# A change to a kernel

A Trainium2 kernel in raw Bass. Each change is traced through the code before it is run; then its result is given, and at the end why.

## The inputs

From the reference program:

~~~python
kernel_name = 'mk_sandwich_d2_jaxref_r8_330f76'
~~~

The reference program's inputs, by name, type and shape:

~~~text
L0_attn_hidden_states: float32 [8, 256, 256]
L0_attn_W_qkv: float32 [8192, 256]
L0_attn_W_z: float32 [4096, 256]
L0_attn_W_a: float32 [32, 256]
L0_attn_W_b: float32 [32, 256]
L0_attn_conv_w: float32 [8192, 4]
L0_attn_A_log: float32 [32]
L0_attn_dt_bias: float32 [32]
L0_attn_norm_w: float32 [128]
L0_attn_W_out: float32 [256, 4096]
L0_ffn_gate_w: float32 [16, 256]
L0_ffn_w_gate: float32 [16, 256, 176]
L0_ffn_w_up: float32 [16, 256, 176]
L0_ffn_w_down: float32 [16, 176, 256]
L0_ffn_sw_gate: float32 [256, 352]
L0_ffn_sw_up: float32 [256, 352]
L0_ffn_sw_down: float32 [352, 256]
L1_attn_Wq: float32 [256, 2048]
L1_attn_Wk: float32 [256, 512]
L1_attn_Wv: float32 [256, 512]
L1_attn_Wo: float32 [2048, 256]
L1_attn_pol_dir: float32 [16]
L1_attn_pol_WA: float32 [256, 32]
L1_attn_pol_WB: float32 [256, 32]
L1_attn_pol_gate: float32 [16]
L1_attn_gtp_gamma: float32 [16]
L1_ffn_lut: float32 [16]
L1_ffn_gate_idx: int32 [688, 256]
L1_ffn_up_idx: int32 [688, 256]
L1_ffn_down_idx: int32 [256, 688]
~~~

## The kernel

This version passes the check below. Parts that the changes do not touch are left out, as marked.

~~~python
from contextlib import ExitStack
import numpy as np
import concourse.bass as bass
from concourse import mybir
ALU = mybir.AluOpType
ACT = mybir.ActivationFunctionType
AX = mybir.AxisListType
F32 = mybir.dt.float32
I32 = mybir.dt.int32
U32 = mybir.dt.uint32
P = 128
B, S, H = 8, 256, 256
TOK = B * S
NT = TOK // P
KT = H // P
# ... lines 16 to 18 left out
NF = 4
# ... lines 20 to 22 left out
def wait(eng, sem, value):
    if isinstance(value, int) and value <= 0:
        return
    eng.wait_ge(sem, value)
# ... lines 27 to 80 left out
def normalise(nc, c, tag, src, first=False, last=None):
    with ExitStack() as stack:
# ... lines 83 to 151 left out
        if last is None:
# ... lines 153 to 164 left out
            def _(act):
                for u in range(NT // 2):
                    act.wait_ge(turned, u + 1)
                    nc.scalar.activation(c.xnT[:, :, u * S:(u + 1) * S],
# ... lines 169 to 172 left out
def delta_gates(nc, c, w_ab, a_log, dt_bias, g_dram):
    with ExitStack() as stack:
# ... lines 175 to 204 left out
        def _(pe):
            pe.wait_ge(loaded, 48)
            for t in range(NT):
                for k in range(KT):
                    ins = nc.tensor.matmul(pab[t // 8][:, t % 8, :], c.xnT[:, k, t * P:(t + 1) * P], wab[:, k, :],
# ... lines 210 to 263 left out
def delta_rule(nc, c, w_qkv, w_z, conv_w, w_out, norm_w, g_dram, steps=STEPS):
    EPS_Q = DELTA_EPS * 4.0 * DK
    with ExitStack() as stack:
        m = Memory(nc, stack)
        wp = m.sb("wp", [P, KT, NF, P])
        wz = m.sb("wz", [P, KT, 2 * P])
        cw = m.sb("cw", [P, HK, NF, TAPS])
# ... lines 271 to 276 left out
        cv = m.sb("cv", [P, NF, S])
        th = m.sb("th", [P, NF, S])
        s2 = m.sb("s2", [P, NF, S])
# ... lines 280 to 297 left out
        cwj = m.sb("cwj", [P, NF, TAPS])
# ... lines 299 to 311 left out
        X0, X1, X2, X3 = (m.ps(f"dx{i}") for i in range(4))
        LV = [m.ps("dLVA"), m.ps("dLVB")]
        TL = [m.ps("dTLA"), m.ps("dTLB")]
        names = ("w_loaded wz_loaded wo_loaded misc_loaded xb_loaded grow_loaded "
                 "qkv_done z_done ssum_done vt_done gram_done s1_done tr_done s64_done r64_done "
                 "z0_done a21_done z1_done o_done ogT_done out_done "
                 "tap_done conv_done thqk_done thv_done silu_done sq_done thz_done zs_done ns_done rk_done "
                 "x32_done x32_copied t32_done t32_copied r32_done sc_done kn_done cols_done arg_done dec_done up_done dg_done r1_done t1_done r_done cm_done "
                 "w_done tr_copied s64_copied r64_copied V_done z0_copied v1_done z1_copied oss_done "
                 "orr_done rs_done og_done ogT_copied acc_done halves tmp_done nq_done zeroed powers").split()
        s = {n: m.sem("d_" + n) for n in names}
        inner = stack.enter_context(ExitStack())
        block = inner.enter_context(nc.Block())
        def head(j):
            return j // B
        def seq(j):
# ... lines 328 to 335 stand in the diff
            sp.dma_start(nw[:, :], norm_w).then_inc(s["misc_loaded"], 16)
            def fixed(value):
                return value if isinstance(value, int) else sp.snap(value)
            def load_decays(j):
                h0, t0 = fixed(2 * head(j)), fixed(seq(j) * S)
                wait(sp, s["arg_done"], 2 * j)
                sp.dma_start(grow[:, :, :], g_dram[None, bass.ds(h0, 2), bass.ds(t0, S)]
                             .to_broadcast([P, 2, S])).then_inc(s["grow_loaded"], 16)
            def load_head(g):
                wait(sp, s["qkv_done"], 2 * B * g)
                sp.dma_start(wp[:, :, :, :], w_qkv[g]).then_inc(s["w_loaded"], 16)
            def load_steps(g):
                load_decays(g * B)
                load_decays(g * B + 1)
                wait(sp, s["z_done"], B * g)
                sp.dma_start(wz[:, :, :], w_z[g]).then_inc(s["wz_loaded"], 16)
                load_decays(g * B + 2)
                wait(sp, s["out_done"], B * g)
                sp.dma_start(wo[:, :, :], w_out[g]).then_inc(s["wo_loaded"], 16)
                with sp.Fori(3, B) as b:
                    load_decays(g * B + b)
            load_head(0)
            load_steps(0)
            with sp.Fori(1, steps // B) as g:
                load_head(g)
                load_steps(g)
# ... lines 362 to 379 stand in the diff
                    pe.wait_ge(s["wz_loaded"], 16 * (head(j) + 1))
                    pe.wait_ge(s["xb_loaded"], 16 * (j + 1))
                    wait(pe, s["zs_done"], j)
                ins = mm(X2[:, t * S:(t + 1) * S], xb[:, k, t * P:(t + 1) * P], wz[:, k, :],
                         start=(k == 0), stop=(k == KT - 1))
                if n == 3:
                    ins.then_inc(s["z_done"], 1)
            def square_sums(j):
                pe.wait_ge(s["sq_done"], j + 1)
                pe.wait_ge(s["conv_done"], 12 * j + 6)
                for i in range(2):
                    for t in range(2):
                        ins = mm(X0[:, 2 * i + t:2 * i + t + 1], sq[:, i, t * P:(t + 1) * P], c.ones[:, 0:1],
                                 start=True, stop=True)
                ins.then_inc(s["ssum_done"], 1)
            def turn_v(j):
                pe.wait_ge(s["silu_done"], 2 * (j + 1))
                for t in range(2):
                    for h in range(2):
                        ins = tr(X1[:, (2 * t + h) * P:(2 * t + h + 1) * P], s2[:, 2 + h, t * P:(t + 1) * P],
                                 c.ident[:, :])
                ins.then_inc(s["vt_done"], 1)
            def gram0(j):
                pe.wait_ge(s["silu_done"], 2 * j + 1)
                wait(pe, s["v1_done"], j - 1)
                mm(TL[1][:, :], s2[:, 0, 0:P], s2[:, 0:2, :], start=True, stop=True).then_inc(s["gram_done"], 1)
            def gram1(j):
                wait(pe, s["z1_copied"], j - 1)
                mm(TL[0][:, 0:S], s2[:, 0, P:S], s2[:, 0:2, P:S], start=True, stop=True).then_inc(s["gram_done"], 1)
# ... lines 409 to 413 left out
            def project_out(j, n):
                t, h = n // 2, n % 2
                if n == 0:
                    pe.wait_ge(s["wo_loaded"], 16 * (head(j) + 1))
                    pe.wait_ge(s["ogT_copied"], j + 1)
                ins = mm(X3[:, t * S:(t + 1) * S], ogT[:, 2 * t + h, :], wo[:, h, :],
                         start=(h == 0), stop=(h == 1))
                if n == 3:
                    ins.then_inc(s["out_done"], 1)
            def join(j, u, l, a):
# ... lines 424 to 430 left out
                for i in (2 * a, 2 * a + 1):
                    ins = mm(LV[a][:, (i % 2) * P:(i % 2 + 1) * P], cm[:, l, i, :], T[u][:, i, :],
                             start=True, stop=True)
                ins.then_inc(s["s1_done"], 1)
            def grow_inverse(j, u, l, a):
# ... lines 436 to 438 left out
                for i in (2 * a, 2 * a + 1):
                    o = (i % 2) * P
                    ins = mm(LV[a][:, 2 * P + o:3 * P + o], R[u][:, i, :], W[:, i, :], start=True, stop=True)
                ins.then_inc(s["tr_done"], 1)
            def join32(j, u, a):
                pe.wait_ge(s["tr_copied"], 2 * LEVELS * j + 2 * (LEVELS - 1) + a + 1)
                for i in (2 * a, 2 * a + 1):
                    for r in (0, 64):
                        ins = mm(LV[a][r + 32:r + 64, (i % 2) * 32:(i % 2 + 1) * 32], dg[u][:, i, r + 32:r + 64],
                                 T[u][:, i, r:r + 32], start=True, stop=True)
                ins.then_inc(s["x32_done"], 1)
            def corner32(j, u, a):
                pe.wait_ge(s["x32_copied"], 2 * j + a + 1)
                pe.wait_ge(s["r_done"], 2 * LEVELS * j + 2 * (LEVELS - 1) + a + 1)
                for i in (2 * a, 2 * a + 1):
                    for r in (0, 64):
                        ins = mm(LV[0][r + 32:r + 64, S + i * 32:S + (i + 1) * 32], R[u][:, i, r + 32:r + 64],
                                 x32[:, i, :], start=True, stop=True)
                ins.then_inc(s["t32_done"], 1)
            def join64(j, u, front):
                pe.wait_ge(s["t32_copied"], j + 1)
                if front:
                    pe.wait_ge(s["up_done"], 4 * (j + 2))
                for i in range(4):
                    ins = mm(TL[0][64:P, i * 64:(i + 1) * 64], dg[u][:, i, 64:P], T[u][:, i, 0:64],
                             start=True, stop=True)
                ins.then_inc(s["s64_done"], 1)
            def corner64(j, u):
                pe.wait_ge(s["s64_copied"], j + 1)
                pe.wait_ge(s["r32_done"], 2 * (j + 1))
                for i in range(4):
                    ins = mm(TL[1][0:64, i * 64:(i + 1) * 64], s64[:, i, :], R[u][:, i, 64:P],
                             start=True, stop=True)
                ins.then_inc(s["r64_done"], 1)
            def solve0(j, u):
                pe.wait_ge(s["r64_copied"], j + 1)
                for h in range(2):
                    ins = mm(TL[0][:, h * P:(h + 1) * P], R[u][:, h, :], V[u][:, 0, h, :], start=True, stop=True)
                ins.then_inc(s["z0_done"], 1)
            def carry(j, u):
                pe.wait_ge(s["z0_copied"], j + 1)
                for h in range(2):
                    ins = mm(TL[1][:, h * P:(h + 1) * P], up[u][:, 2, h, :], Z0[:, h, :], start=True, stop=True)
                ins.then_inc(s["a21_done"], 1)
            def solve1(j, u):
                pe.wait_ge(s["v1_done"], j + 1)
                for h in range(2):
                    ins = mm(TL[0][:, h * P:(h + 1) * P], R[u][:, 2 + h, :], V1[:, h, :], start=True, stop=True)
                ins.then_inc(s["z1_done"], 1)
            def output_of_0(j, u):
                wait(pe, s["acc_done"], j)
                for t in range(2):
                    for h in range(2):
                        mm(X3[:, (2 * t + h) * P:(2 * t + h + 1) * P], up[u][:, 4 + 2 * t, h, :], Z0[:, h, :],
                           start=(t == 0 and h == 0), stop=(t == 0), skip_group_check=True)
            def output_of_1(j, u):
                pe.wait_ge(s["z1_copied"], j + 1)
                for h in range(2):
                    ins = mm(X3[:, (2 + h) * P:(3 + h) * P], up[u][:, 3, h, :], Z1[:, h, :],
# ... lines 498 to 507 stand in the diff
                    join(j, u, 0, 0)
                if tail:
                    corner64(j - 1, v)
                if levels:
                    join(j, u, 0, 1)
                if out:
# ... lines 514 to 525 stand in the diff
                    solve0(j - 1, v)
# ... lines 527 to 551 stand in the diff
                    solve1(j - 1, v)
                if levels:
                    grow_inverse(j, u, 2, 1)
                if front:
# ... lines 556 to 561 stand in the diff
                    join(j, u, 3, 1)
                if tail:
                    output_of_0(j - 1, v)
                if levels:
                    grow_inverse(j, u, 3, 0)
                if tail:
                    output_of_1(j - 1, v)
# ... lines 569 to 609 stand in the diff
            def load_taps(j):
                wait(act, s["conv_done"], 12 * j)
                act.wait_ge(s["misc_loaded"], 32)
                f(cwj[:, :, :], cw[:, head(j), :, :], ACT.Copy).then_inc(s["cols_done"], 1)
                act.wait_ge(s["cols_done"], j + 1)
            def load_tokens(j):
                act.dma_start(xb[:, :, :], c.xnT[:, :, bass.ds(seq(j) * S, S)]).then_inc(s["xb_loaded"], 16)
            def tanh_z(j):
                act.wait_ge(s["z_done"], j + 1)
                wait(act, s["zs_done"], j)
                f(thz[:, :, :], X2[:, :].rearrange("p (t n) -> p t n", t=2), ACT.Tanh, scale=0.5)\
                    .then_inc(s["thz_done"], 1)
            def copy_ogT(j):
# ... lines 623 to 625 left out
            def copy_level(j, u, l, a):
                act.wait_ge(s["tr_done"], 2 * (LEVELS * j + l) + a + 1)
                f(T[u][:, 2 * a:2 * a + 2, :], LV[a][:, S:2 * S].rearrange("p (i t) -> p i t", i=2), ACT.Copy)\
                    .then_inc(s["tr_copied"], 1)
# ... lines 630 to 638 left out
            def tanh_qkv(j, n):
                act.wait_ge(s["conv_done"], 12 * j + 6 * n + 6)
                wait(act, s["silu_done"], 2 * j)
                f(th[:, 2 * n:2 * n + 2, :], cv[:, 2 * n:2 * n + 2, :], ACT.Tanh, scale=0.5)\
                    .then_inc(s[("thqk_done", "thv_done")[n]], 1)
            def squares(j):
                act.wait_ge(s["silu_done"], 2 * j + 1)
# ... lines 646 to 655 left out
            def copy_V(j, u):
                act.wait_ge(s["vt_done"], j + 1)
                act.wait_ge(s["kn_done"], j + 1)
                wait(act, s["v1_done"], j - 1)
                wait(act, s["z0_done"], j - 1)
                for t in range(2):
                    f(V[u][:, t, :, :], X1[:, t * S:(t + 1) * S].rearrange("p (h d) -> p h d", h=2), ACT.Copy,
                      scale=kn[:, t:t + 1]).then_inc(s["V_done"], 1)
            def copy_z(j, bank, done, to, copied):
                act.wait_ge(s[done], j + 1)
                f(to[:, :, :], bank[:, 0:S].rearrange("p (h d) -> p h d", h=2), ACT.Copy).then_inc(s[copied], 1)
            def copy64(j):
                act.wait_ge(s["s64_done"], j + 1)
                f(s64[64:P, :, :], TL[0][64:P, 0:S].rearrange("p (i t) -> p i t", i=4), ACT.Copy)\
                    .then_inc(s["s64_copied"], 1)
            def corner64(j, u):
                act.wait_ge(s["r64_done"], j + 1)
                f(R[u][0:64, :, 64:P], TL[1][0:64, 0:S].rearrange("p (i t) -> p i t", i=4), ACT.Copy, scale=-1.0)\
                    .then_inc(s["r64_copied"], 1)
            def output_squares(j):
                act.wait_ge(s["o_done"], j + 1)
                wait(act, s["orr_done"], j)
                for i in range(4):
# ... lines 679 to 703 stand in the diff
                if levels:
                    copy_level(j, u, 2, 0)
                if tail:
                    copy_z(j - 1, TL[0], "z1_done", Z1, "z1_copied")
                if levels:
# ... lines 709 to 744 stand in the diff
            stt = nc.vector.scalar_tensor_tensor
            def seed_inverse(j, u):
                vec.wait_ge(s["up_done"], 4 * (j + 1))
                wait(vec, s["r1_done"], j)
                nc.vector.tensor_tensor(seed[:, :, :], dg[u], c.level[:, 0:1, :].to_broadcast([P, 4, P]), ALU.mult)\
                    .then_inc(s["tmp_done"], 1)
                vec.wait_ge(s["tmp_done"], j + 1)
                wait(vec, s["z1_done"], j - 1)
                nc.vector.tensor_tensor(R[u], seed[:, :, :], c.ident[:, None, :].to_broadcast([P, 4, P]), ALU.add)\
                    .then_inc(s["r1_done"], 1)
                vec.wait_ge(s["r1_done"], j + 1)
                nc.vector.transpose(T[u].rearrange("p i t -> p (i t)"), R[u].rearrange("p i t -> p (i t)"))\
                    .then_inc(s["t1_done"], 1)
            def turn_level(j, u, l, a):
                vec.wait_ge(s["tr_copied"], 2 * (LEVELS * j + l) + a + 1)
                nc.vector.transpose(R[u][:, 2 * a:2 * a + 2, :].rearrange("p i t -> p (i t)"),
                                    T[u][:, 2 * a:2 * a + 2, :].rearrange("p i t -> p (i t)"))\
                    .then_inc(s["r_done"], 1)
# ... lines 763 to 776 left out
            def w_of_level(j, l, a):
                vec.wait_ge(s["s1_done"], 2 * (LEVELS * j + l) + a + 1)
                nc.vector.tensor_tensor(W[:, 2 * a:2 * a + 2, :], c.ident[:, None, :].to_broadcast([P, 2, P]),
                                        LV[a][:, 0:S].rearrange("p (i t) -> p i t", i=2), ALU.subtract)\
                    .then_inc(s["w_done"], 1)
            def accumulate(j):
                vec.wait_ge(s["out_done"], j + 1)
                wait(vec, s["acc_done"], j)
                rows = c.y[:, bass.ds(2 * seq(j), 2), :]
                nc.vector.tensor_tensor(rows, rows, X3[:, :].rearrange("p (t n) -> p t n", t=2), ALU.add)\
                    .then_inc(s["acc_done"], 1)
            def silu_z(j):
                vec.wait_ge(s["thz_done"], j + 1)
                stt(out=zs[:, :, :], in0=thz[:, :, :], scalar=1.0, in1=X2[:, :].rearrange("p (t n) -> p t n", t=2),
                    op0=ALU.add, op1=ALU.mult).then_inc(s["zs_done"], 1)
            def other_tap(j, n):
                bank, shift, i = (X0, X1)[n // 6], n % 6 // 2 + 1, n // 6 * 2 + n % 2
                vec.wait_ge(s["tap_done"], 4 * j + 2 * (n // 6) + 2)
                if n % 6 >= 2:
                    vec.wait_ge(s["conv_done"], 12 * j + n - 1)
                stt(out=cv[:, i, shift:S], in0=bank[:, (i % 2) * S:(i % 2 + 1) * S - shift],
                    scalar=cwj[:, i, TAPS - 1 - shift:TAPS - shift], in1=cv[:, i, shift:S],
                    op0=ALU.mult, op1=ALU.add).then_inc(s["conv_done"], 1)
            def silu_qkv(j, n):
                vec.wait_ge(s[("thqk_done", "thv_done")[n]], j + 1)
                stt(out=s2[:, 2 * n:2 * n + 2, :], in0=th[:, 2 * n:2 * n + 2, :], scalar=1.0,
                    in1=cv[:, 2 * n:2 * n + 2, :], op0=ALU.add, op1=ALU.mult).then_inc(s["silu_done"], 1)
            def columns(j):
                wait(vec, s["sc_done"], j)
                wait(vec, s["dec_done"], 4 * j)
                tiles, heads = bass.ds(2 * seq(j), 2), bass.ds(2 * head(j), 2)
# ... lines 808 to 810 left out
            def norms(j):
# ... lines 812 to 814 left out
                nc.vector.tensor_scalar(ns[:, :], X0[:, 0:4], 4.0 * DELTA_EPS ** 2, None, ALU.max)\
                    .then_inc(s["ns_done"], 1)
                vec.wait_ge(s["ns_done"], j + 1)
# ... lines 818 to 827 left out
            def scale_gram(j, u, tile, h):
# ... lines 829 to 835 left out
                bank, d = (TL[1], dec[:, h, 0:S]) if tile == 0 else (TL[0], dec[:, h, S:3 * P])
                stt(out=to.rearrange("p (x n) t -> p x n t", x=2),
                    in0=bank[:, 0:2 * n * P].rearrange("p (x n t) -> p x n t", x=2, n=n),
                    scalar=sc[:, tile, h:h + 1],
                    in1=d.rearrange("p (n t) -> p n t", n=n)[:, None, :, :].to_broadcast([P, 2, n, P]),
                    op0=ALU.mult, op1=ALU.mult).then_inc(s["up_done"], 1)
            def root_mean_square(j, u):
                vec.wait_ge(s["oss_done"], 4 * (j + 1))
                vec.wait_ge(s["nq_done"], j + 1)
                wait(vec, s["rs_done"], j)
                stt(out=orr[:, :].rearrange("p (t h) -> p t h", t=2), in0=oss[:, :].rearrange("p (t h) -> p t h", t=2),
                    scalar=4.0 / DK, in1=nq[u][:, :, None].to_broadcast([P, 2, 2]),
                    op0=ALU.mult, op1=ALU.add).then_inc(s["orr_done"], 1)
            def q_guard(j, u):
                vec.wait_ge(s["ns_done"], j + 1)
# ... lines 851 to 884 stand in the diff
                    w_of_level(j, 1, 0)
                if front:
                    other_tap(j + 1, 6)
                if levels:
                    w_of_level(j, 1, 1)
                if front:
                    other_tap(j + 1, 7)
                if levels:
                    turn_level(j, u, 1, 0)
                if front:
                    other_tap(j + 1, 8)
                if levels:
                    turn_level(j, u, 1, 1)
                if front:
# ... lines 899 to 910 stand in the diff
                    other_tap(j + 1, 10)
                if levels:
                    turn_level(j, u, 2, 1)
                if front:
                    other_tap(j + 1, 11)
                if out:
                    accumulate(j - 2)
                if levels:
# ... lines 919 to 929 stand in the diff
                    scale_gram(j + 1, v, 0, 0)
                    scale_gram(j + 1, v, 0, 1)
                if levels:
                    turn32(j, u)
                if front:
                    scale_gram(j + 1, v, 1, 0)
                    scale_gram(j + 1, v, 1, 1)
            nc.vector.memset(c.y[:, :, :], 0.0).then_inc(s["zeroed"], 1)
            nc.vector.memset(s64[0:64, :, :], 0.0).then_inc(s["zeroed"], 1)
            vec.wait_ge(s["zeroed"], 2)
            for n in range(12):
                other_tap(0, n)
            columns(0)
            silu_qkv(0, 0)
            silu_qkv(0, 1)
            norms(0)
            q_guard(0, 0)
            for n in range(4):
# ... lines 948 to 957 stand in the diff
            tt = nc.gpsimd.tensor_tensor
            def exponents(j):
                pool.wait_ge(s["grow_loaded"], 16 * (j + 1))
                wait(pool, s["dec_done"], 4 * j)
                tt(arg[:, :, 0:S], grow[:, :, :], c.cut[:, None, :].to_broadcast([P, 2, S]), ALU.add)\
                    .then_inc(s["arg_done"], 1)
                tt(arg[:, :, S:3 * P], grow[:, :, P:S], c.cut[:, None, 0:P].to_broadcast([P, 2, P]), ALU.add)\
                    .then_inc(s["arg_done"], 1)
            def joining_blocks(j, u, levels):
                pool.wait_ge(s["up_done"], 4 * (j + 1))
                for l in levels:
                    wait(pool, s["s1_done"], 2 * LEVELS * (j - 1) + 2 * l + 2)
                    tt(cm[:, l, :, :], dg[u], c.level[:, l + 1:l + 2, :].to_broadcast([P, 4, P]), ALU.mult)\
                        .then_inc(s["cm_done"], 1)
            def key_norm(j):
                pool.wait_ge(s["ns_done"], j + 1)
                wait(pool, s["V_done"], 2 * j)
                tt(kn[:, :], ns[:, 0:2], half[:, 0:2], ALU.pow).then_inc(s["kn_done"], 1)
            def output_scale(j):
                pool.wait_ge(s["orr_done"], j + 1)
                wait(pool, s["og_done"], j)
                tt(rs[:, :], orr[:, :], mhalf[:, :], ALU.pow).then_inc(s["rs_done"], 1)
            nc.gpsimd.memset(half[:, :], 0.5).then_inc(s["powers"], 1)
# ... lines 981 to 987 stand in the diff
                    output_scale(j - 2)
                if levels:
                    joining_blocks(j, u, range(2, LEVELS))
                if front:
                    exponents(j + 1)
                    key_norm(j + 1)
            exponents(0)
# ... lines 995 to 1004 stand in the diff
CH = 512
NCH = TOK // CH
class FeedForward:
    def __init__(self, m, tag, xnT, gate, up, down, inner, y, banks):
        self.tag, self.xnT, self.gate, self.up, self.down, self.y = tag, xnT, gate, up, down, y
        self.tiles = [(i, min(P, inner - i)) for i in range(0, inner, P)]
        self.n = len(self.tiles)
        self.pairs, self.out = [(banks[0], banks[1]), (banks[2], banks[3]), (banks[4], banks[5])], banks[6:8]
        self.th = m.sb(tag + "th", [P, 2, CH])
        self.gated = m.sb(tag + "gated", [P, 2, CH])
        self.hid = m.sb(tag + "hid", [P, self.n, CH])
        self.inner_done, self.tanh_done, self.gated_done, self.hid_done, self.out_done, self.out_copied = (
            m.sem(tag + n) for n in ("inner_done", "tanh_done", "gated_done", "hid_done", "out_done", "out_copied"))
    def tensor(self, nc, pe, c):
        for i, (lo, rows) in enumerate(self.tiles):
            t = c * self.n + i
            wait(pe, self.hid_done, t - 2)
            for w, bank in ((self.gate, self.pairs[i % 3][0]), (self.up, self.pairs[i % 3][1])):
                for k in range(KT):
                    ins = nc.tensor.matmul(bank[0:rows, :], w[:, k, lo:lo + rows],
                                           self.xnT[:, k, bass.ds(c * CH, CH)], start=(k == 0), stop=(k == KT - 1))
# ... lines 1026 to 1035 left out
    def scalar(self, nc, act, c):
# ... lines 1037 to 1042 left out
        for half in range(2):
            act.wait_ge(self.out_done, 2 * c + half + 1)
            nc.scalar.activation(self.y[:, bass.ds(4 * c + 2 * half, 2), :],
# ... lines 1046 to 1065 left out
def experts(nc, c, gate_w, w_gate, w_up, w_down, sw_gate, sw_up, sw_down, rows_dram, out_dram):
    NSLOT = E * CAP
    with ExitStack() as stack:
# ... lines 1069 to 1088 left out
        before = m.sb("before", [P, NT, E])
# ... lines 1090 to 1108 left out
        ff = FeedForward(m, "sh_", c.xnT, sg, su, sd, I_S, c.y, banks)
# ... lines 1110 to 1122 left out
        def _(sp):
# ... lines 1124 to 1134 left out
            def load(e, u):
# ... lines 1136 to 1145 left out
                sp.dma_start(xe[:, u, :], rows_dram[e * CAP:(e + 1) * CAP, :] if isinstance(e, int)
                             else rows_dram[bass.ds(e * CAP, CAP), :]).then_inc(rows_loaded[u], 16)
            load(0, 0)
            load(1, 1)
            with sp.Fori(1, E // 2) as q:
# ... lines 1151 to 1153 left out
        def _(pool):
# ... lines 1155 to 1159 left out
            for t in range(NT):
                for k in range(TOPK):
                    nc.gpsimd.indirect_dma_start(
                        out=rows_dram, out_offset=bass.IndirectOffsetOnAxis(ap=slot_i[:, k, t:t + 1], axis=0),
# ... lines 1164 to 1167 left out
            for t in range(NT):
                for k in range(TOPK):
                    nc.gpsimd.indirect_dma_start(
                        out=got[:, t, k, :], out_offset=None, in_=out_dram,
                        in_offset=bass.IndirectOffsetOnAxis(ap=slot_i[:, k, t:t + 1], axis=0))\
# ... lines 1173 to 1176 left out
        def _(pe):
            mm, tr = nc.tensor.matmul, nc.tensor.transpose
            pe.wait_ge(s["small_loaded"], 16)
            for t in range(NT):
                for k in range(KT):
                    ins = mm(banks[6][:, t * E:(t + 1) * E], c.xnT[:, k, t * P:(t + 1) * P], gw[:, k, :],
# ... lines 1183 to 1185 left out
            mm(banks[6][:, 0:NT * E], c.tri_strict[:, :], mask[:, :, :], start=True, stop=False)
            mm(banks[6][:, 0:NT * E], c.ones[:, :], before[:, :, :], start=False, stop=True)\
# ... lines 1188 to 1194 left out
            def inner(e, u):
# ... lines 1196 to 1198 left out
                for n, w in enumerate((wg, wu)):
                    for i, (lo, rows) in enumerate(((0, P), (P, IR))):
                        for k in range(KT):
                            ins = mm(GU[u][0:rows, (2 * n + i) * P:(2 * n + i + 1) * P], w[:, u, k, lo:lo + rows],
                                     xT[:, u, k, :], start=(k == 0), stop=(k == KT - 1))
                ins.then_inc(s["inner_done"], 1)
            def outer(e, u):
                pe.wait_ge(s["hid_done"], e + 1)
                wait(pe, s["outer_copied"], e - 1)
                mm(EO[u][:, 0:H], hT[:, u, 0, :], wd0[:, u, :], start=True, stop=False)
                mm(EO[u][:, 0:H], hT[0:IR, u, 1, :], wd1[:, u, :], start=False, stop=True)\
# ... lines 1210 to 1227 left out
            with pe.Fori(2, E // 2) as q:
# ... lines 1229 to 1235 left out
        def _(act):
# ... lines 1237 to 1250 left out
            def second(e, u):
# ... lines 1252 to 1254 left out
                to = out_dram[e * CAP:(e + 1) * CAP, :] if isinstance(e, int) else out_dram[bass.ds(e * CAP, CAP), :]
# ... lines 1256 to 1265 left out
            with act.Fori(2, E // 2) as q:
# ... lines 1267 to 1272 left out
        def _(vec):
# ... lines 1274 to 1347 left out
            with vec.Fori(1, E // 2) as q:
# ... lines 1349 to 1375 left out
def attention_bias(nc, c, wa, wb, pol_dir, pol_gate, gtp):
    with ExitStack() as stack:
# ... lines 1378 to 1408 left out
        def _(pe):
            pe.wait_ge(loaded, 80)
            for i in range(2 * NCH):
                wait(pe, copied, i - 3)
                for k in range(KT):
                    ins = nc.tensor.matmul(banks[i % 4][0:RANK, :], wab[:, k, i // NCH, :],
                                           c.xnT[:, k, (i % NCH) * CH:(i % NCH + 1) * CH],
# ... lines 1416 to 1467 left out
def softmax_attention(nc, c, w_att, wo_att, rope):
    with ExitStack() as stack:
# ... lines 1470 to 1493 left out
        def seq(j):
            return j % B
        @block.sync
        def _(sp):
            sp.dma_start(tab[:, :, :], rope).then_inc(s["tab_loaded"], 16)
            def load_tokens(j):
                t0 = seq(j) * S if isinstance(j, int) else sp.snap(seq(j) * S)
                wait(sp, s["projected"], 3 * j - 2)
                sp.dma_start(xs[:, :, :], c.xnT[:, :, bass.ds(t0, S)]).then_inc(s["x_loaded"], 16)
            def load(g):
# ... lines 1504 to 1508 left out
                with sp.Fori(1, B) as b:
                    load_tokens(B * g + b)
            load(0)
            with sp.Fori(1, HKV) as g:
                load(g)
        @block.tensor
        def _(pe):
            mm, tr = nc.tensor.matmul, nc.tensor.transpose
            def project(j):
                pe.wait_ge(s["w_loaded"], 16 * (head(j) + 1))
                pe.wait_ge(s["x_loaded"], 16 * (j + 1))
                wait(pe, s["multiplied"], 9 * j)
                wait(pe, s["v_copied"], j)
                toks = bass.ds(seq(j) * S, S)
                for k in range(KT):
                    mm(KV[:, 0:S], wat[:, k, QG * P:(QG + 1) * P], c.xnT[:, k, toks],
                       start=(k == 0), stop=(k == KT - 1))
                for t in range(2):
                    for k in range(KT):
                        ins = mm(KV[:, S + t * P:S + (t + 1) * P], xs[:, k, t * P:(t + 1) * P],
                                 wat[:, k, (QG + 1) * P:], start=(k == 0), stop=(k == KT - 1))
                ins.then_inc(s["projected"], 1)
                for q in range(QG):
                    for k in range(KT):
                        ins = mm((QA, QB)[q // 2][:, (q % 2) * S:(q % 2 + 1) * S], wat[:, k, q * P:(q + 1) * P],
                                 c.xnT[:, k, toks], start=(k == 0), stop=(k == KT - 1))
                    if q % 2:
                        ins.then_inc(s["projected"], 1)
            def scores(j, h):
                pe.wait_ge(s["turned_qk"], 3 * j + 2 + h // 2)
                wait(pe, s["oT_copied"], 4 * j - 3 + h)
                mm(SH[h][:, 0:P], qk[:, h, 0:P], qk[:, QG, 0:P], start=True, stop=True)
                mm(SH[h][:, P:SC], qk[:, h, P:S], qk[:, QG, :], start=True, stop=True)\
# ... lines 1542 to 1547 left out
            def values(j, h):
                pe.wait_ge(s["pT_copied"], 4 * j + h + 1)
                pe.wait_ge(s["v_copied"], j + 1)
                mm(SH[h][:, 0:S], v[:, 0, :], pT[:, h, 0:S], start=True, stop=False, skip_group_check=True)
                mm(SH[h][:, P:S], v[:, 1, :], pT[:, h, S:SC], start=False, stop=True, skip_group_check=True)\
                    .then_inc(s["pv_done"], 1)
            def out(j, h):
# ... lines 1555 to 1558 left out
                for t in range(2):
                    ins = mm(OUT[:, t * H:(t + 1) * H], oT[:, h, t * P:(t + 1) * P], wot[:, h, :],
# ... lines 1561 to 1563 left out
            def step(j, last=False):
                for h in range(QG):
                    scores(j, h)
                if not last:
                    project(j + 1)
# ... lines 1569 to 1580 left out
            project(0)
            step(0)
            with pe.Fori(1, ASTEPS - 1) as j:
# ... lines 1584 to 1586 left out
        def _(pool):
# ... lines 1588 to 1595 left out
            with pool.Fori(1, ASTEPS) as j:
                turned(j)
        @block.scalar
        def _(act):
# ... lines 1600 to 1635 left out
            with act.Fori(1, ASTEPS - 1) as j:
# ... lines 1637 to 1639 left out
        def _(vec):
            stt, tt, ts = nc.vector.scalar_tensor_tensor, nc.vector.tensor_tensor, nc.vector.tensor_scalar
            def rotate(j):
                for i, (bank, lo, n, o) in enumerate(((KV, QG, 1, 2), (QA, 0, 2, 0), (QB, 2, 2, 0))):
                    vec.wait_ge(s["projected"], 3 * j + i + 1)
                    wait(vec, s["turned_qk"], 3 * j - 2 + i)
                    src = bank[:, 0:n * S].rearrange("p (n t) -> p n t", n=n)
# ... lines 1647 to 1651 left out
            def bias(j):
                for h in range(QG):
                    wait(vec, s["exp_done"], 8 * (j - 1) + 2 * h + 2)
                    n = QG * head(j) + h
                    stt(out=sc[:, h, :], in0=c.mt[:, bass.ds(seq(j), 1), :][:, 0, :], scalar=c.gh[:, bass.ds(n, 1)],
                        in1=c.nb[:, bass.ds(n, 1), :][:, 0, :], op0=ALU.mult, op1=ALU.add).then_inc(s["biased"], 1)
# ... lines 1658 to 1675 left out
            def add_output(j):
                vec.wait_ge(s["out_done"], j + 1)
                wait(vec, s["y_added"], j)
                rows = c.y[:, bass.ds(2 * seq(j), 2), :]
# ... lines 1680 to 1695 left out
            with vec.Fori(1, ASTEPS - 1) as j:
# ... lines 1697 to 1703 left out
def table_feed_forward(nc, c, lut, index):
    with ExitStack() as stack:
# ... lines 1706 to 1716 left out
        ff = FeedForward(m, "tf_", c.xnT, gate, up, down, INNER, c.y, banks)
# ... lines 1718 to 1765 left out
def build(nc, stack, a, out=None, layers=("delta", "experts", "softmax", "ffn"), steps=STEPS):
# ... lines 1767 to 1776 left out
    c.xnT = m.sb("xnT", [P, KT, TOK])
# ... lines 1778 to 1783 left out
    with ExitStack() as layer:
# ... lines 1785 to 1787 left out
        if "delta" in layers:
# ... lines 1789 to 1792 left out
            delta_rule(nc, c, a["w_qkv"], a["w_z"], a["conv_w"], a["w_out"], a["norm_w"], g_dram, steps)
# ... lines 1794 to 1865 left out
~~~

## The check

Each version is built for the chip and then run in the instruction-level simulator with its race detector on. The run must end, and the outputs must be finite and agree with the reference within bounds. A version can fail by a data race, a semaphore race, a deadlock, NaN or inf, wrong values, a read of memory that it has not written, or a refusal by the build. The simulator fills memory that was never written with NaN and refuses most reads of bytes that still belong to an earlier tile.

## Change 1, to the kernel above

~~~diff
--- before.py
+++ after.py
@@ -328,8 +328,8 @@
             return j % B
         def parts(j):
             if not isinstance(j, int):
-                return True, True, True, True
-            return j + 1 < steps, j < steps, 0 <= j - 1 < steps, j >= 2
+                return True, True, True, True, True
+            return j + 2 < steps, j + 1 < steps, j < steps, 0 <= j - 1 < steps, j >= 2
         @block.sync
         def _(sp):
             sp.dma_start(cw[:, :, :, :], conv_w).then_inc(s["misc_loaded"], 16)
@@ -362,18 +362,19 @@
         @block.tensor
         def _(pe):
             mm, tr = nc.tensor.matmul, nc.tensor.transpose
-            def project(j):
+            def project(j, bank, f0):
+                for f in (f0, f0 + 1):
+                    for k in range(KT):
+                        ins = mm(bank[:, (f - f0) * S:(f - f0 + 1) * S], wp[:, k, f, :],
+                                 c.xnT[:, k, bass.ds(seq(j) * S, S)], start=(k == 0), stop=(k == KT - 1))
+                ins.then_inc(s["qkv_done"], 1)
+            def project_kq(j):
                 pe.wait_ge(s["w_loaded"], 16 * (head(j) + 1))
-                for bank, f0 in ((X0, 0), (X1, 2)):
-                    if f0 == 0:
-                        wait(pe, s["ns_done"], j)
-                    else:
-                        wait(pe, s["V_done"], 2 * j)
-                    for f in (f0, f0 + 1):
-                        for k in range(KT):
-                            ins = mm(bank[:, (f - f0) * S:(f - f0 + 1) * S], wp[:, k, f, :],
-                                     c.xnT[:, k, bass.ds(seq(j) * S, S)], start=(k == 0), stop=(k == KT - 1))
-                    ins.then_inc(s["qkv_done"], 1)
+                wait(pe, s["ns_done"], j)
+                project(j, X0, 0)
+            def project_v(j):
+                wait(pe, s["V_done"], 2 * j)
+                project(j, X1, 2)
             def project_z(j, n):
                 t, k = n // KT, n % KT
                 if n == 0:
@@ -498,10 +499,10 @@
                              start=False, stop=True, skip_group_check=True)
                 ins.then_inc(s["o_done"], 1)
             def body(j, u):
-                front, levels, tail, out = parts(j)
+                ahead, front, levels, tail, out = parts(j)
                 v = 1 - u
                 if front:
-                    project(j + 1)
+                    project_v(j + 1)
                 if tail:
                     join64(j - 1, v, levels)
                 if levels:
@@ -514,12 +515,12 @@
                     turn_output(j - 2)
                 if levels:
                     grow_inverse(j, u, 0, 0)
-                if tail:
-                    project_z(j - 1, 0)
+                if out:
+                    project_out(j - 2, 0)
                 if levels:
                     grow_inverse(j, u, 0, 1)
                 if out:
-                    project_out(j - 2, 0)
+                    project_out(j - 2, 1)
                 if levels:
                     join(j, u, 1, 0)
                 if tail:
@@ -527,25 +528,23 @@
                 if levels:
                     join(j, u, 1, 1)
                 if out:
-                    project_out(j - 2, 1)
+                    project_out(j - 2, 2)
                 if levels:
                     grow_inverse(j, u, 1, 0)
                 if out:
-                    project_out(j - 2, 2)
+                    project_out(j - 2, 3)
                 if levels:
                     grow_inverse(j, u, 1, 1)
                 if tail:
                     carry(j - 1, v)
-                if out:
-                    project_out(j - 2, 3)
                 if levels:
                     join(j, u, 2, 0)
                 if tail:
-                    project_z(j - 1, 1)
+                    project_z(j - 1, 0)
                 if levels:
                     join(j, u, 2, 1)
                 if tail:
-                    project_z(j - 1, 2)
+                    project_z(j - 1, 1)
                 if levels:
                     grow_inverse(j, u, 2, 0)
                 if tail:
@@ -556,6 +555,8 @@
                     gram0(j + 1)
                 if levels:
                     join(j, u, 3, 0)
+                if tail:
+                    project_z(j - 1, 2)
                 if front:
                     square_sums(j + 1)
                 if levels:
@@ -569,41 +570,43 @@
                 if levels:
                     grow_inverse(j, u, 3, 1)
                 if front:
+                    turn_v(j + 1)
+                if levels:
+                    join32(j, u, 0)
+                if front:
                     gram1(j + 1)
                 if levels:
-                    join32(j, u, 0)
+                    join32(j, u, 1)
+                if ahead:
+                    project_kq(j + 2)
+                if levels:
+                    corner32(j, u, 0)
                 if tail:
                     project_z(j - 1, 3)
                 if levels:
-                    join32(j, u, 1)
-                if front:
-                    turn_v(j + 1)
-                if levels:
-                    corner32(j, u, 0)
                     corner32(j, u, 1)
             pe.wait_ge(s["misc_loaded"], 32)
-            project(0)
+            project_kq(0)
+            project_v(0)
             square_sums(0)
             turn_v(0)
             gram0(0)
             gram1(0)
+            project_kq(1)
             for j in range(3):
                 body(j, j % 2)
-            with pe.Fori(1, steps // 2 - 1) as q:
+            with pe.Fori(1, steps // 2 - 2) as q:
                 body(2 * q + 1, 1)
                 body(2 * q + 2, 0)
-            for j in range(steps - 1, steps + 2):
+            for j in range(steps - 3, steps + 2):
                 body(j, j % 2)
         @block.scalar
         def _(act):
             f = nc.scalar.activation
-            def last_tap(j):
-                act.wait_ge(s["misc_loaded"], 32)
-                for i in range(NF):
-                    act.wait_ge(s["qkv_done"], 2 * j + i // 2 + 1)
-                    if i == 0:
-                        wait(act, s["silu_done"], 2 * j)
-                        wait(act, s["thv_done"], j)
+            def last_tap(j, n):
+                act.wait_ge(s["qkv_done"], 2 * j + n + 1)
+                wait(act, s["silu_done"], 2 * j)
+                for i in (2 * n, 2 * n + 1):
                     bank = (X0, X1)[i // 2]
                     f(cv[:, i, :], bank[:, (i % 2) * S:(i % 2 + 1) * S], ACT.Copy,
                       scale=cwj[:, i, TAPS - 1:TAPS]).then_inc(s["tap_done"], 1)
@@ -679,25 +682,24 @@
                     f(osq[:, i, :], X3[:, i * P:(i + 1) * P], ACT.Square, accum_out=oss[:, i:i + 1])\
                         .then_inc(s["oss_done"], 1)
             def body(j, u):
-                front, levels, tail, out = parts(j)
-                if front:
-                    load_taps(j + 1)
-                    last_tap(j + 1)
+                ahead, front, levels, tail, out = parts(j)
+                if front:
+                    last_tap(j + 1, 1)
                 if tail:
                     copy64(j - 1)
+                    corner64(j - 1, 1 - u)
+                if levels:
+                    copy_level(j, u, 0, 0)
+                    copy_level(j, u, 0, 1)
                 if out:
                     copy_ogT(j - 2)
                 if tail:
-                    corner64(j - 1, 1 - u)
-                if levels:
-                    copy_level(j, u, 0, 0)
-                    copy_level(j, u, 0, 1)
-                if tail:
                     copy_z(j - 1, TL[0], "z0_done", Z0, "z0_copied")
+                if levels:
+                    copy_level(j, u, 1, 0)
                 if front:
                     tanh_qkv(j + 1, 0)
                 if levels:
-                    copy_level(j, u, 1, 0)
                     copy_level(j, u, 1, 1)
                 if front:
                     decays(j + 1)
@@ -709,36 +711,41 @@
                     copy_level(j, u, 2, 1)
                 if front:
                     squares(j + 1)
+                    tanh_qkv(j + 1, 1)
                 if levels:
                     copy_level(j, u, 3, 0)
-                if front:
-                    tanh_qkv(j + 1, 1)
-                if levels:
                     copy_level(j, u, 3, 1)
                     copy_x32(j, 0)
                     copy_x32(j, 1)
                     copy_t32(j, u)
                 if tail:
                     output_squares(j - 1)
+                if front:
+                    copy_V(j + 1, 1 - u)
+                if ahead:
+                    load_taps(j + 2)
+                    last_tap(j + 2, 0)
+                if tail:
                     tanh_z(j - 1)
                 if tail and levels:
                     load_tokens(j)
-                if front:
-                    copy_V(j + 1, 1 - u)
             load_tokens(0)
             load_taps(0)
-            last_tap(0)
+            last_tap(0, 0)
+            last_tap(0, 1)
             tanh_qkv(0, 0)
             tanh_qkv(0, 1)
             squares(0)
             decays(0)
             copy_V(0, 0)
+            load_taps(1)
+            last_tap(1, 0)
             for j in range(3):
                 body(j, j % 2)
-            with act.Fori(1, steps // 2 - 1) as q:
+            with act.Fori(1, steps // 2 - 2) as q:
                 body(2 * q + 1, 1)
                 body(2 * q + 2, 0)
-            for j in range(steps - 1, steps + 2):
+            for j in range(steps - 3, steps + 2):
                 body(j, j % 2)
         @block.vector
         def _(vec):
@@ -851,34 +858,34 @@
                 wait(vec, s["orr_done"], j - 1)
                 nc.vector.tensor_scalar(nq[u][:, :], ns[:, 2:4], 4.0 * EPS_Q, None, ALU.mult).then_inc(s["nq_done"], 1)
             def body(j, u):
-                front, levels, tail, out = parts(j)
+                ahead, front, levels, tail, out = parts(j)
                 v = 1 - u
                 if levels:
                     seed_inverse(j, u)
                 if out:
                     root_mean_square(j - 2, u)
-                    silu_z(j - 2)
                 if tail and levels:
                     q_guard(j, u)
                 if front:
                     other_tap(j + 1, 0)
                     other_tap(j + 1, 1)
+                    other_tap(j + 1, 2)
                 if levels:
                     w_of_level(j, 0, 0)
                 if out:
+                    silu_z(j - 2)
                     gate_output(j - 2)
                 if levels:
                     w_of_level(j, 0, 1)
                 if front:
-                    other_tap(j + 1, 2)
+                    other_tap(j + 1, 3)
                 if levels:
                     turn_level(j, u, 0, 0)
                 if front:
-                    other_tap(j + 1, 3)
+                    other_tap(j + 1, 4)
                 if levels:
                     turn_level(j, u, 0, 1)
                 if front:
-                    other_tap(j + 1, 4)
                     other_tap(j + 1, 5)
                     columns(j + 1)
                 if levels:
@@ -899,12 +906,12 @@
                     other_tap(j + 1, 9)
                 if levels:
                     w_of_level(j, 2, 0)
+                if front:
+                    silu_qkv(j + 1, 0)
+                if levels:
+                    w_of_level(j, 2, 1)
                 if tail:
                     second_tile(j - 1, v)
-                if levels:
-                    w_of_level(j, 2, 1)
-                if front:
-                    silu_qkv(j + 1, 0)
                 if levels:
                     turn_level(j, u, 2, 0)
                 if front:
@@ -919,11 +926,11 @@
                     w_of_level(j, 3, 0)
                     w_of_level(j, 3, 1)
                 if front:
+                    silu_qkv(j + 1, 1)
+                if levels:
+                    turn_level(j, u, 3, 0)
+                if front:
                     norms(j + 1)
-                if levels:
-                    turn_level(j, u, 3, 0)
-                if front:
-                    silu_qkv(j + 1, 1)
                 if levels:
                     turn_level(j, u, 3, 1)
                 if front:
@@ -948,10 +955,10 @@
                 scale_gram(0, 0, n // 2, n % 2)
             for j in range(3):
                 body(j, j % 2)
-            with vec.Fori(1, steps // 2 - 1) as q:
+            with vec.Fori(1, steps // 2 - 2) as q:
                 body(2 * q + 1, 1)
                 body(2 * q + 2, 0)
-            for j in range(steps - 1, steps + 2):
+            for j in range(steps - 3, steps + 2):
                 body(j, j % 2)
         @block.gpsimd
         def _(pool):
@@ -981,7 +988,7 @@
             nc.gpsimd.memset(mhalf[:, :], -0.5).then_inc(s["powers"], 1)
             pool.wait_ge(s["powers"], 2)
             def body(j, u):
-                front, levels, tail, out = parts(j)
+                ahead, front, levels, tail, out = parts(j)
                 if levels:
                     joining_blocks(j, u, range(0, 2))
                 if out:
@@ -995,10 +1002,10 @@
             key_norm(0)
             for j in range(3):
                 body(j, j % 2)
-            with pool.Fori(1, steps // 2 - 1) as q:
+            with pool.Fori(1, steps // 2 - 2) as q:
                 body(2 * q + 1, 1)
                 body(2 * q + 2, 0)
-            for j in range(steps - 1, steps + 2):
+            for j in range(steps - 3, steps + 2):
                 body(j, j % 2)
         inner.close()
         m.clear()
~~~

### Trace

1. The hunks, in order.
 - `parts` gains `ahead` (`j + 2 < steps`).
 - PE: `project` is split into `project_kq` (bank X0, waits `w_loaded`, `ns_done`) and `project_v` (bank X1, waits `V_done`); both increment `qkv_done`.
 - PE `body`: `project_v(j + 1)` at the top; `project_out` pieces (X3, `ogT_copied`) move one slot earlier, `project_z` pieces (X2, xb) later; `turn_v` moves before `gram1`; `project_kq(j + 2)` comes near the end. The prologue gains `project_kq(1)`; loop bounds shrink.
 - ACT: `last_tap(j, n)` handles one bank and drops the `misc_loaded` and `thv_done` waits. In `body`, `copy_ogT` moves behind `corner64` and both level-0 `copy_level` calls; `tanh_qkv`, `copy_V`, `load_taps` and `tanh_z` move.
 - DVE: taps run earlier, and `silu_z`, `silu_qkv`, `second_tile` and `norms` move.
 - PE, ACT, DVE and Pool: the loop becomes `Fori(1, steps // 2 - 2)` with a tail from `steps - 3`. Pool only unpacks one more value.

2. Loop bounds. The static bodies are 0, 1, 2. The loop's q = 1 gives bodies 3 and 4; the last q, `steps // 2 - 3`, gives `steps - 5` and `steps - 4`. The tail is `steps - 3` to `steps + 1`. No body is skipped or repeated. Body `steps - 4` asks for `project_kq(steps - 2)`, so taking all five parts as True in the loop is right. Body `steps - 3` asks for `steps - 1`, the last valid one. This closes for an even `steps`.

3. `qkv_done` numbering. PE issues kq(0), v(0), kq(1), then v(1) in body 0, kq(2) at its end, v(2) in body 1. The counts are 1, 2, 3, 4, 5, 6. `last_tap(j, n)` waits `2 * j + n + 1`: kq(1) needs 3 and v(1) needs 4, which matches. For head g, `load_head` waits `qkv_done` 16g, reached by v(8g-1) at the start of body 8g-2; kq(8g), later in that body, waits `w_loaded` 16(g+1). No overwrite of `wp` in use.

4. X0 reuse. Does kq(j+2) overwrite sums or taps still being read? `project_kq` waits `ns_done` at j+2, so `norms(j + 1)` has read `X0[:, 0:4]`. Those sums were written after `pe.wait_ge(s["conv_done"], 12 * j + 6)`, so the X0 taps had finished. Closed. X1: v(j+1) waits `V_done` 2(j+1), which is both copies of `copy_V(j)`; `turn_v(j + 1)` waits `silu_done` 2(j+2), past the X1 taps.

5. `cv` and `cwj`, each a single buffer. `last_tap(j + 2, 0)` writes `cv[:, 0:2]` after `silu_done` 2(j+2), so both silu steps of j+1 have finished, and each of those had waited for its tanh; the dropped `thv_done` wait is implied. `load_taps(j + 2)` rewrites all of `cwj` after `conv_done` 12(j+2), which follows every tap of j+1. `load_taps` keeps `misc_loaded` 32 and its own `cols_done` wait, so `last_tap` reads written bytes. In the prologue `load_taps(1)` waits `conv_done` 12, and DVE's twelve taps of step 0 give that. Closed.

6. `tap_done` numbering. ACT's order is (0,0), (0,1), (1,0), then (1,1) in body 0: totals 2, 4, 6, 8. `other_tap(1, 0)` waits 6 and `other_tap(1, 6)` waits 8. Right.

7. `s2` reuse. `silu_qkv(j + 1, 0)` overwrites what `gram1(j)` reads. It needs tanh, taps and kq(j+1); kq(j+1) is issued after `gram1(j)`, and the Trainium skill's TensorE page states that matmuls start and complete in program order. The later `qkv_done` therefore covers the gram reads. For `s2[:, 2:4]`, v(j+1) waits `V_done`, which follows `vt_done`. Closed.

8. The moved output work in body 2, the first with `out` True. Can PE's wait on `ogT_copied` be met where it now stands? The PE order after the patch is:
 - `turn_output(0)`
 - `grow_inverse(2, u, 0, 0)`
 - `project_out(0, 0)`
 - `grow_inverse(2, u, 0, 1)`

 `project_out` with n == 0 holds `pe.wait_ge(s["ogT_copied"], j + 1)`, here 1. ACT must therefore complete `copy_ogT(0)` first.

9. The ACT order in body 2 after the patch is `last_tap(3, 1)`, `copy64(1)`, `corner64(1, ...)`, `copy_level(2, u, 0, 0)`, `copy_level(2, u, 0, 1)`, `copy_ogT(0)`. `copy_level` waits `act.wait_ge(s["tr_done"], 2 * (LEVELS * j + l) + a + 1)`. With j = 2, l = 0, a = 0 the value is 4·LEVELS + 1, and with a = 1 it is 4·LEVELS + 2.
 `tr_done` rises by one per `grow_inverse`. Bodies 0 and 1 give 2·LEVELS each, so 4·LEVELS before body 2. `grow_inverse(2, u, 0, 0)` brings 4·LEVELS + 1; the next rise comes only from `grow_inverse(2, u, 0, 1)`.

10. Closing the loop:
 - PE stands at `project_out(0, 0)` for `ogT_copied` 1.
 - ACT stands at `copy_level(2, u, 0, 1)` for `tr_done` 4·LEVELS + 2.
 - The increment ACT needs lies behind PE's wait, and the one PE needs lies behind ACT's wait.

 Could `ogT_copied` come from elsewhere? The body of `copy_ogT` is left out, but its name, its sole place in ACT's body and the removed order agree that it is the producer, with j = 0 the first. No printed line on another engine increments it. Could an engine run past its wait? Each stream is in order; TensorE's early fetch of weights does not move a matmul past another.
 The old order escaped this: `copy_ogT(j - 2)` preceded every `copy_level`, and `project_out(j - 2, 0)` followed `grow_inverse(j, u, 0, 1)`. Both moves together form the cycle.

11. Is anything before it blocking or racing? Up to that point in body 2, ACT's `copy64(1)` needs `join64(1)`, and `corner64` needs PE's `corner64(1)`; both precede PE's wait. DVE supplies `gate_output(0)` after `w_of_level(2, 0, 0)`, and `silu_z(0)` needs `tanh_z(0)` from body 1. `load_tokens(1)`, body 1's rewrite of xb, still follows `tanh_z(0)`, which waits `z_done` 1. These are satisfiable, so both engines do reach the cycle.

12. Remaining places, briefly. `gram1` still waits `z1_copied` before TL[0]. No new tile is allocated, so space does not change. No new operand kind appears.

13. Weighing: buffer reuse, numbering and bounds close. The one fault is the two-engine cycle between `project_out(j - 2, 0)` and `copy_level(j, u, 0, 1)`, certain on every schedule at j = 2. The forecast is a deadlock in the delta layer's third body.

Verdict before the run: it deadlocks (chance of passing: 3 in 100).

### Result

The version deadlocked.

~~~text
DeadlockException: Deadlock detected!
simulate(): machine quiescent with 26 timeline(s) still parked — deadlock:
  Core 0: ACT waits for PE, PE waits for ACT.
  The program has branches, so an instruction said to be still to come may never run.
  Core 0: ACT is stuck at I-2243 (Activation, kernel.py:631): d_tr_done (Sem132) is 17 and must be >= 18. PE I-911 (Matmult, kernel.py:442) wou
~~~

## Trying a fix

Steps 8 to 10 found this cycle. `d_tr_done` 17 is 4·LEVELS + 1 with four levels, and 18 is what `copy_level(2, u, 0, 1)` wants; PE I-911 is its `grow_inverse` matmul. The message is cut after "wou". Moving `copy_ogT` one call earlier keeps the earlier `project_out`.

~~~diff
--- before.py
+++ after.py
@@ -691,7 +691,8 @@
                 if levels:
                     copy_level(j, u, 0, 0)
-                    copy_level(j, u, 0, 1)
                 if out:
                     copy_ogT(j - 2)
+                if levels:
+                    copy_level(j, u, 0, 1)
                 if tail:
                     copy_z(j - 1, TL[0], "z0_done", Z0, "z0_copied")
~~~

`copy_ogT(j - 2)` now needs only `turn_output(j - 2)`, which PE issues before `grow_inverse(j, u, 0, 0)`, so `project_out` can pass and the second `grow_inverse` follows. No count or tile changes. The other waits recounted across a whole body close. What remains is a second fault hidden by the first, in the left-out waits of `decays`, `second_tile` or `copy_t32`; that is a modest risk. Chance of passing: 88 in 100.

The patched version passed the check.

The pass confirms that the cycle is gone; the patched version was not run on a chip. The patch cures the fault and gives up the place of `copy_ogT` behind both level-0 copies. By the same waits, moving `project_out(j - 2, 0)` behind the second `grow_inverse` would also break the cycle, at the cost of that earlier start; it was not run. The forecast's "needs only `turn_output(j - 2)`" is wrong: `copy_level(j, u, 0, 0)` and its `tr_done` wait come first on ACT. The `grow_inverse(j, u, 0, 0)` that this wait counts stands ahead of PE's wait, so no cycle remains there.

## Why change 1 failed

A wait on an in-order stream can be met only if the increment that it counts does not itself depend on work behind that wait; this follows from the code's waits. Here the moves of `project_out(j - 2, 0)` and `copy_ogT(j - 2)` together broke this.

A chip would hang too: the Trainium skill's page on hangs names an unsatisfiable set of semaphore waits as a cause. Not run there.

The trace in hindsight. Steps 8 to 10 decided it, and they hold. Step 10 took `copy_ogT` as the producer of `ogT_copied` from its name, since its body is left out; the ACT–PE pair in the message and the repair, which moves only that call relative to one `copy_level`, support this. The buffer-reuse and numbering checks in steps 3 to 7 are consistent with the pass of the patched version, which keeps those lines. The run showed no second fault.

To carry over. When work is interleaved anew on in-order engines, list the waits of the streams around each moved call. Follow each wait to the increment that it needs, and on to the waits that stand ahead of that increment; this path must never lead back to the first wait. One wait that stands ahead of an increment another engine needs is harmless as long as the code holds enough increments to reach its own count and no such loop closes.
